# A change to a kernel

A Trainium2 kernel in raw Bass. Each change is traced through the code before it is run; then its result is given, and at the end why.

## The inputs

From the reference program:

~~~python
kernel_name = 'mk_adj_preln_d2_adj_r2_16781a'
_drawn_inputs = setup_inputs
def setup_inputs(seed: int=0):
    np.random.seed(seed)
    _w = jnp.asarray
    def _rec_inputs():
        import jax
        import jax.numpy as jnp
        _gk = jax.random.key(seed)
        x = -0.0002928 + 1 * jax.random.normal(jax.random.fold_in(_gk, 1), (4096, 256), jnp.float32)
        _a = jax.random.bernoulli(jax.random.fold_in(_gk, 2), 0.000976562, (4096, 4096))
        _af = _a.astype(jnp.float32)
        adj = _af
        return (x, adj)
    x, adj = _rec_inputs()
    def _L0_gnn_setup():
        import jax, jax.numpy as jnp
        import numpy as np
        N = 4096
        D_IN = 256
        D_OUT = 256
        NEG_BIG = -9000000000000000.0
        key = jax.random.key(seed)
        kx, ka, kw, kb, kn, ke = jax.random.split(key, 6)
        x = jax.random.normal(kx, (N, D_IN), dtype=jnp.float32)
        adj = (jax.random.uniform(ka, (N, N)) > 0.9).astype(jnp.float32)
        stdv = 1.0 / np.sqrt(D_OUT)
        weight = jax.random.uniform(kw, (D_IN, D_OUT), minval=-stdv, maxval=stdv, dtype=jnp.float32)
        bias = jax.random.uniform(kb, (D_OUT,), minval=-stdv, maxval=stdv, dtype=jnp.float32)
        node_w = jax.random.uniform(kn, (D_IN, 1), minval=-1.0, maxval=1.0, dtype=jnp.float32)
        stdv_e = 1.0 / np.sqrt(D_IN)
        edge_w = jax.random.uniform(ke, (D_IN, D_IN), minval=-stdv_e, maxval=stdv_e, dtype=jnp.float32)
        return {'x': x, 'adj': adj, 'weight': weight, 'bias': bias, 'node_w': node_w, 'edge_w': edge_w}
    _L0_gnn_all = _L0_gnn_setup()
    _L0_gnn_in = {k: v for k, v in _L0_gnn_all.items() if k in ('weight', 'bias', 'node_w', 'edge_w')}
    del _L0_gnn_all
    def _L1_gnn_setup():
        import jax, jax.numpy as jnp
        import numpy as np
        N = 4096
        DIN = 256
        DOUT = 256
        key = jax.random.key(seed)
        k1, k2, k3 = jax.random.split(key, 3)
        H_in = jax.random.normal(k1, (N, DIN), dtype=jnp.float32)
        u = jax.random.uniform(k2, (N, N), dtype=jnp.float32)
        upper = (u < 0.005).astype(jnp.float32)
        upper = jnp.triu(upper, k=1)
        A = upper + upper.T
        limit = np.sqrt(6.0 / (DIN + DOUT)).astype(np.float32)
        W = jax.random.uniform(k3, (DIN, DOUT), dtype=jnp.float32, minval=-limit, maxval=limit)
        return {'H_in': H_in, 'A': A, 'W': W}
    _L1_gnn_all = _L1_gnn_setup()
    _L1_gnn_in = {k: v for k, v in _L1_gnn_all.items() if k in ('W',)}
    del _L1_gnn_all
    return {'x': x, 'adj': adj, 'L0_gnn_weight': _L0_gnn_in['weight'], 'L0_gnn_bias': _L0_gnn_in['bias'], 'L0_gnn_node_w': _L0_gnn_in['node_w'], 'L0_gnn_edge_w': _L0_gnn_in['edge_w'], 'L1_gnn_W': _L1_gnn_in['W']}
def setup_inputs(seed=0):
    import zlib
    import numpy as np
    out = dict(_drawn_inputs(seed))
    spreads = {}
    factors = {'L0_gnn_weight': 8.0, 'L0_gnn_node_w': 8.0, 'L0_gnn_edge_w': 8.0}
    for name, (base, spread) in spreads.items():
        noise = np.random.default_rng([zlib.crc32(name.encode()), seed]).standard_normal(out[name].shape)
        drawn = base * np.exp(spread * noise) if base else spread * noise
        out[name] = jnp.asarray(drawn.astype(out[name].dtype))
    for name, factor in factors.items():
        out[name] = (out[name] * factor).astype(out[name].dtype)
    return out
~~~

## The kernel

This version passes the check below. Parts that the changes do not touch are left out, as marked.

~~~python
from contextlib import ExitStack
import concourse.bass as bass
from concourse import mybir
F32 = mybir.dt.float32
BF16 = mybir.dt.bfloat16
I32 = mybir.dt.int32
U32 = mybir.dt.uint32
ALU = mybir.AluOpType
ACT = mybir.ActivationFunctionType
AX = mybir.AxisListType
P = 128
N = 4096
D = 256
T = N // P
KC = D // P
SC = 512
NS = N // SC
NEG_BIG = -9000000000000000.0
EPS = 1e-5
RMAX = bass.bass_isa.ReduceOp.max
BLK = 256
NBLK = N // BLK
KD = 5
TOP = 16
L = TOP + 4 + 2
LO = L - KD
LC = L + LO + 1
NOWHERE = 1.0e15
BATCH = 2
NB = T // BATCH
LB = 16
CH = KD + 1
SLOTS = 6
RING = 6
LEAD = 3
ABUF = 3
GRP = 8
GROUPS = [(0, 8), (8, 16), (16, 24), (24, 30), (30, 32)]
GW = D + 1
EARLY = 8
PER_I = 6
ZTURN = 4
class Signal:
    def __init__(self, sem, per=1):
        self.sem, self.per = sem, per
    def by(self, ins):
        return ins.then_inc(self.sem, 1)
    def wait(self, eng, t, k=None):
        eng.wait_ge(self.sem, t * self.per + (self.per if k is None else k))
def edge_path(nc, flag, x, adj, w0, bias, node_w, edge_w, w1, out, table0, table1):
# ... lines 51 to 56 left out
    with ctx:
        def sb(name, shape, dt=F32):
            return ctx.enter_context(nc.sbuf_tensor(name, shape, dt))
        def bank(name):
            return ctx.enter_context(nc.psum_tensor(name, [P, SC], F32))
        def sem(name):
            return ctx.enter_context(nc.semaphore(name))
        def sig(name, per=1):
            return Signal(sem(name), per)
        X = sb("X", [P, T, D])
        G = sb("G", [P, T, GW])
        A = sb("A", [P, ABUF, N])
        AH = A[:].bitcast(BF16).rearrange("p b (n two) -> p b n two", two=2)[:, :, :, 1]
        HJ = sb("HJ", [P, SLOTS, CH, D])
        W = sb("W", [P, T, TOP + 8])
        VAL = sb("VAL", [P, T, L])
        PEN = sb("PEN", [P, T, L])
        DEG = sb("DEG", [P, T])
        CUM = sb("CUM", [P, LB, LO])
        HALF = sb("HALF", [P, T])
        NEGC = sb("NEGC", [P, T])
        NBR = sb("NBR", [P, T, CH], U32)
        ROW = sb("ROW", [P, T])
        SQ = sb("SQ", [P, T, 2])
        NATT = sb("NATT", [P, T])
        MV = sb("MV", [P, T, 2])
        VE = sb("VE", [P, GRP, 2])
# ... lines 84 to 86 left out
        RSTD = sb("RSTD", [P, T])
        NEGM = sb("NEGM", [P, T])
        DINV = sb("DINV", [P, T])
        MZ = sb("MZ", [P, KC, GW])
        EW = sb("EW", [P, KC, D])
        EWT = sb("EWT", [P, KC, D])
        W0 = sb("W0", [P, KC, D])
        W1 = sb("W1", [P, KC, D])
        BIAS = sb("BIAS", [P, D])
# ... lines 96 to 104 left out
        POW = sb("POW", [P, NBLK, P], BF16)
        C2 = sb("C2", [P, 2, BLK])
        PT = sb("PT", [P, BATCH, TOP + 2], U32)
        RES = sb("RES", [P, BATCH, TOP])
        EI = sb("EI", [P, BATCH, L], U32)
        WI = sb("WI", [P, BATCH, L], I32)
        WN = sb("WN", [P, BATCH, L], I32)
        DV = sb("DV", [P, BATCH, KD])
        PLC = sb("PLC", [P, BATCH, LO])
        LST = sb("LST", [P, LB, LC])
        DIST = sb("DIST", [P, 2, P])
        R = sb("R", [P, RING, P])
        RT = sb("RT", [P, RING, P])
        MAT = sb("MAT", [P, RING, LO])
# ... lines 119 to 121 left out
        SD = sb("SD", [P, RING, KD])
        SO = sb("SO", [P, 2])
        SM = sb("SM", [P, 2, LO])
        SR = sb("SR", [P, 2, L + 1])
        MS = sb("MS", [P, 2])
        EX = sb("EX", [P, 2, L + 1])
# ... lines 128 to 130 left out
        WE = sb("WE", [P, 2])
        DG = sb("DG", [P, 2, CH, P])
        ZT = sb("ZT", [P, 2, KC, P])
        st = sb("st", [P, 2, 6])
        HT = DG[:].rearrange("p s c n -> p (s c n)")[:, 0:4 * KC * P].rearrange("p (s c n) -> p s c n", s=4, c=KC)
        junk = sb("junk", [P, N // 2], BF16)
        YD, YS, Y2 = prod, C2, junk[:].bitcast(F32).rearrange("p (b d) -> p b d", b=4)[:, 0:2, :]
        OT = junk[:].bitcast(F32).rearrange("p (b d) -> p b d", b=4)[:, 2:4, :]
        zs = sb("zs", [P, 8])
        badm, badn = DIST[:, 0, 0:T], DIST[:, 1, 0:T]
        bC = [bank("code0"), bank("code1")]
        bL, bG, bB, bW, bZ, bO = (bank(n) for n in ("lists", "g_rows", "by_row", "at_edges", "z", "o"))
        PL = bL[:, 0:2 * LO + 1]
        BR = bB[:, 0:LO]
        WT = bW[:, 0:LO]
        PFX = bL[:, 256:256 + BATCH]
        ZROW, ZALL, ZSUM = bO[0:1, 0:P], bO[:, 264:265], bO[:, 272:273]
# ... lines 148 to 157 left out
        stored0 = [sem(f"table0_stored{i}") for i in range(T // GRP)]
        z_top, z_row, z_max, z_all, z_neg, z_exp, z_sum, z_inv, z_att = (sem(f"node_{n}") for n in ("row_max", "max_turned", "max", "max_spread", "max_negated", "exp", "sum", "inverse", "attention"))
        code, top8, cleared, found, checked = sig("coded"), sig("top8"), sig("top8_cleared"), sig("found"), sig("squares_summed", 2)
        dec = Signal(sem("decoded"), 12 + BATCH)
# ... lines 162 to 167 left out
        smask, smax, expd = sig("scores_masked", 2), sig("row_max"), sig("exponentials")
        inv, rscale = sig("row_inverse"), sig("row_scale")
        wt_ps, wedge, diag = sig("weights_at_edges"), sig("edge_weight"), sig("diagonals", CH)
        zt_ps, zt_sb, o_ps, x1, stat1, aggr1 = (sig(n) for n in ("z_product", "z_kept", "o_product", "x1", "stats1", "means1"))
        ve1, sq1, inv1, rd1, nm1 = (sig(n) for n in ("var1", "root1", "inverse1", "scale1", "negmean1"))
        h1 = sig("h1")
# ... lines 174 to 178 left out
        NGRP = T // GRP
        block = ctx.enter_context(nc.Block())
        def late(i):
            a = EARLY + PER_I * i
            return range(a, min(a + PER_I, T)) if i >= 0 else range(0)
# ... lines 184 to 193 left out
            def load(t):
                if t >= ABUF:
                    code.wait(sp, t - ABUF)
                    checked.wait(sp, t - ABUF)
                sp.dma_start(A[:, t % ABUF, :], adj_t[t]).then_inc(in_a[t % ABUF], 16)
# ... lines 199 to 216 left out
        def _(g):
# ... lines 218 to 225 left out
            def gather(t, table, sems):
                for c in range(CH):
                    g.indirect_dma_start(out=HJ[:, t % SLOTS, c, :], out_offset=None, in_=table,
                                         in_offset=bass.IndirectOffsetOnAxis(ap=NBR[:, t, c:c + 1], axis=0)).then_inc(sems[t % SLOTS], 16)
            for t in range(T):
# ... lines 231 to 233 left out
                gather(t, table0, gath)
            g.wait_ge(stored1, 16 * len(GROUPS))
            for t in range(T):
                if t < SLOTS:
# ... lines 238 to 245 left out
        def _(v):
            V = nc.vector
# ... lines 248 to 257 left out
            def v_stat(t):
                if t % GRP == 0:
                    v.wait_ge(in_x[t // GRP], 16)
                stat0.by(V.bn_stats(st[:, t % 2, :], X[:, t, :]))
                stat0.wait(v, t)
                aggr0.by(V.bn_aggr(MV[:, t, :], st[:, t % 2, :]))
            def roots0(i):
                gs = slice(i * GRP, (i + 1) * GRP)
                sq0.wait(v, i)
                rstd0.by(V.reciprocal(RSTD[:, gs], SQ0[:, i, :]))
                rstd0.wait(v, i)
                negm0.by(V.scalar_tensor_tensor(NEGM[:, gs], MV[:, gs, 0], -1.0, RSTD[:, gs], ALU.mult, ALU.mult))
            def keep_ht(t):
                turned0.wait(v, t)
                if t >= 4:
                    g_ps.wait(v, t - 4)
                ht0.by(V.tensor_copy(HT[:, t % 4].rearrange("p c n -> p (c n)"), bT[t % 2][:, 0:D]))
            def top(t):
                code.wait(v, t)
                top8.by(V.max(W[:, t, 0:8], bC[t % 2][:, 0:BLK]))
            def clear(t):
                top8.wait(v, t)
                cleared.by(V.match_replace(C2[:, t % 2, :], W[:, t, 0:8], bC[t % 2][:, 0:BLK], 0.0))
            def rest(t):
                cleared.wait(v, t)
                found.by(V.max(W[:, t, 8:16], C2[:, t % 2, :]))
            def decode(b):
                ts = slice(b * BATCH, (b + 1) * BATCH)
                ls = slice(b * BATCH % LB, b * BATCH % LB + BATCH)
                step = lambda k: dec.wait(v, b, k)
                WU = W[:, ts, :].bitcast(U32)
                found.wait(v, ts.stop - 1)
                dec.by(V.tensor_scalar(PT[:, :, 0:TOP], WU[:, :, 0:TOP], 0x7F800000, None, ALU.bitwise_and))
                step(1)
                dec.by(V.tensor_tensor(RES[:], W[:, ts, 0:TOP], PT[:, :, 0:TOP].bitcast(F32), ALU.subtract))
                step(2)
                for j in range(BATCH):
                    dec.by(V.max(W[:, b * BATCH + j, TOP:TOP + 8], RES[:, j, :]))
                step(2 + BATCH)
                dec.by(V.tensor_scalar(PT[:, :, TOP:], WU[:, :, TOP:TOP + 2], 0x7F800000, None, ALU.bitwise_and))
                step(3 + BATCH)
                dec.by(V.tensor_tensor(W[:, ts, TOP + 4:L], W[:, ts, TOP:TOP + 2], PT[:, :, TOP:].bitcast(F32), ALU.subtract))
                step(4 + BATCH)
                dec.by(V.tensor_copy(WI[:], W[:, ts, 0:L]))
                dec.by(V.tensor_scalar(EI[:], WU[:, :, 0:L], 15, 0xFF00, ALU.logical_shift_right, ALU.bitwise_and))
                dec.by(V.tensor_scalar(VAL[:, ts, :], W[:, ts, 0:L], float(BLK), None, ALU.is_ge))
                step(5 + BATCH)
                dec.by(V.tensor_scalar(WN[:], WI[:], BLK - 1, None, ALU.bitwise_and))
                step(7 + BATCH)
                dec.by(V.tensor_scalar(PEN[:, ts, :], VAL[:, ts, :], NEG_BIG, -NEG_BIG, ALU.mult, ALU.add))
                if b >= LB // BATCH:
                    listed.wait(v, (b - LB // BATCH + 1) * BATCH - 1)
                step(8 + BATCH)
                dec.by(V.scalar_tensor_tensor(LST[:, ls, 0:L], EI[:], -float(135 * BLK + N), WN[:], ALU.add, ALU.add))
                dec.by(V.reduce_sum(DEG[:, ts], VAL[:, ts, :], AX.X))
                for j in range(BATCH):
                    t = b * BATCH + j
                    ins = V.tensor_tensor_scan(CUM[:, t % LB, :], VAL[:, t, KD:L], VAL[:, t, KD:L], 0.0, ALU.add, ALU.bypass)
                ins.then_inc(count.sem, 1)
                step(10 + BATCH)
                dec.by(V.tensor_tensor(DV[:], LST[:, ls, 0:KD], VAL[:, ts, 0:KD], ALU.mult))
                count.wait(v, b)
                half.by(V.tensor_scalar(HALF[:, ts], CUM[:, ls, LO - 1], 0.5, -0.5, ALU.mult, ALU.add))
                step(12 + BATCH)
                nbrd.by(V.tensor_scalar(NBR[:, ts, 0:KD], DV[:], float(N), float(N), ALU.add, ALU.min))
            def positions(b):
                ts = slice(b * BATCH, (b + 1) * BATCH)
                ls = slice(b * BATCH % LB, b * BATCH % LB + BATCH)
                prefix.wait(v, b)
                place.by(V.tensor_tensor(PLC[:], CUM[:, ls, :], PFX.unsqueeze(2).broadcast_to([P, BATCH, LO]), ALU.add))
                half.wait(v, b)
                place.by(V.scalar_tensor_tensor(NEGC[:, ts], PFX, -1.0, HALF[:, ts], ALU.mult, ALU.subtract))
                place.wait(v, b, 1)
                place.by(V.tensor_tensor(LST[:, ls, L:L + LO], PLC[:], VAL[:, ts, KD:L], ALU.mult))
            def rows_matrix(t):
                dist.wait(v, t)
                if t >= RING:
                    wt_ps.wait(v, t - RING)
                rmat.by(V.tensor_scalar(R[:, t % RING, :], DIST[:, t % 2, :], HALF[:, t:t + 1], None, ALU.is_le))
            def matches(t):
                listed.wait(v, t)
                match.by(V.tensor_scalar(MAT[:, t % RING, :], PL[:, LO:2 * LO], par1[:], None, ALU.is_equal))
                row.by(V.tensor_copy(ROW[:, t:t + 1], PL[:, 2 * LO:]))
            def neighbours(t):
                match.wait(v, t)
                jr.by(V.tensor_tensor_reduce(out=tl[:], in0=PL[:, 0:LO], in1=MAT[:, t % RING, :], scale=1.0, scalar=0.0,
                                             op0=ALU.mult, op1=ALU.add, accum_out=js[:]))
            def last_neighbour(t):
                jr.wait(v, t)
                nbr.by(V.tensor_scalar(NBR[:, t, KD:CH], js[:], float(N), float(N), ALU.add, ALU.min))
            def edge_matrix(t, signal):
                row.wait(v, t)
                signal.by(V.tensor_scalar(RT[:, t % RING, :], col1[:], ROW[:, t:t + 1], None, ALU.is_equal))
            def direct_score(t, k):
                n = CH * t + k
                if k == 0:
                    v.wait_ge(gath[t % SLOTS], 16 * CH * (t // SLOTS + 1))
                    g_sb.wait(v, t)
                if n >= 2:
                    v.wait_ge(score.sem, n - 1)
                score.by(V.tensor_tensor_reduce(out=prod[:, n % 2], in0=G[:, t, 0:D], in1=HJ[:, t % SLOTS, k, :], scale=1.0, scalar=0.0,
                                                op0=ALU.mult, op1=ALU.add, accum_out=SD[:, t % RING, k:k + 1]))
            def edge_score(t):
                n = CH * t + KD
                gexp.wait(v, t)
                v.wait_ge(score.sem, n - 1)
                score.by(V.tensor_tensor_reduce(out=prod[:, n % 2], in0=bG[:, 0:D], in1=HJ[:, t % SLOTS, KD, :], scale=1.0, scalar=0.0,
                                                op0=ALU.mult, op1=ALU.add, accum_out=SO[:, t % 2:t % 2 + 1]))
            def place_score(t):
                score.wait(v, t)
                scm.by(V.tensor_scalar(SM[:, t % 2, :], MAT[:, t % RING, :], SO[:, t % 2:t % 2 + 1], None, ALU.mult))
            def mask(t):
                if t >= 2:
                    expd.wait(v, t - 2)
                smask.by(V.tensor_tensor(SR[:, t % 2, 0:KD], PEN[:, t, 0:KD], SD[:, t % RING, :], ALU.subtract))
                srow.wait(v, t)
                smask.by(V.tensor_tensor(SR[:, t % 2, KD:L], PEN[:, t, KD:L], BR, ALU.subtract))
            def row_max(t):
                smask.wait(v, t)
                smax.by(V.tensor_reduce(MS[:, t % 2:t % 2 + 1], SR[:, t % 2, :], AX.X, ALU.min))
            def diagonal(t, k):
                if k == 0:
                    expd.wait(v, t)
                    if t >= 2:
                        zt_ps.wait(v, t - 2)
                diag.by(V.tensor_scalar(DG[:, t % 2, k, :], ident[:], EX[:, t % 2, k:k + 1], None, ALU.mult))
            def edge_weight(t):
                wt_ps.wait(v, t)
                wedge.by(V.tensor_tensor_reduce(out=tl[:], in0=WT, in1=MAT[:, t % RING, :], scale=1.0, scalar=0.0,
                                                op0=ALU.mult, op1=ALU.add, accum_out=WE[:, t % 2:t % 2 + 1]))
            def weighted_matrix(t):
                wedge.wait(v, t)
                diag.by(V.tensor_scalar(DG[:, t % 2, KD, :], RT[:, t % RING, :], WE[:, t % 2:t % 2 + 1], None, ALU.mult))
            def inverse(t):
                expd.wait(v, t)
                inv.by(V.reciprocal(rs[:, t % 4:t % 4 + 1], es[:, t % 4:t % 4 + 1]))
            def row_scale(t):
                inv.wait(v, t)
                rscale.by(V.tensor_tensor(rsn[:, t % 2:t % 2 + 1], rs[:, t % 4:t % 4 + 1], NATT[:, t:t + 1], ALU.mult))
            def attended(t):
                o_ps.wait(v, t)
                rscale.wait(v, t)
                if t % GRP == 0:
                    xb.wait(v, t // GRP)
                x1.by(V.scalar_tensor_tensor(X[:, t, :], bO[:, 0:D], rsn[:, t % 2:t % 2 + 1], X[:, t, :], ALU.mult, ALU.add))
            def stats1(t):
                x1.wait(v, t)
                stat1.by(V.bn_stats(st[:, t % 2, :], X[:, t, :]))
            def means1(t):
                stat1.wait(v, t)
                aggr1.by(V.bn_aggr(MV[:, t, :], st[:, t % 2, :]))
            def norm_a(i):
                a, b = GROUPS[i]
                aggr1.wait(v, b - 1)
                V.tensor_scalar_add(VE[:, 0:b - a, 0], MV[:, a:b, 1], EPS)
                ve1.by(V.tensor_scalar_add(VE[:, 0:b - a, 1], DEG[:, a:b], 1.0))
            def norm_b(i):
                a, b = GROUPS[i]
                sq1.wait(v, i)
                inv1.by(V.reciprocal(RT2[:, 0:b - a], RT2[:, 0:b - a]))
                inv1.wait(v, i)
                V.tensor_copy(DINV[:, a:b], RT2[:, 0:b - a, 1])
                rd1.by(V.tensor_tensor(RSTD[:, a:b], RT2[:, 0:b - a, 0], RT2[:, 0:b - a, 1], ALU.mult))
                rd1.wait(v, i)
                nm1.by(V.scalar_tensor_tensor(NEGM[:, a:b], MV[:, a:b, 0], -1.0, RSTD[:, a:b], ALU.mult, ALU.mult))
            def variance0(i):
                aggr0.wait(v, (i + 1) * GRP - 1)
                ve0.by(V.tensor_scalar_add(VE0[:, i, :], MV[:, i * GRP:(i + 1) * GRP, 1], EPS))
            for i in range(NGRP):
                for t in range(i * GRP, (i + 1) * GRP):
                    v_stat(t)
                    if i >= 1 and t % GRP == 1:
                        roots0(i - 1)
                variance0(i)
                if i == 0:
                    v.wait_ge(m_ps, 1)
                    V.tensor_copy(MZ[:, :, 0:D], bO[:].rearrange("p (c n) -> p c n", c=KC)).then_inc(m_sb, 1)
                    for k in range(NBLK):
                        ins = V.tensor_scalar(POW[:, k, :], ident[:], float(BLK << k), None, ALU.mult)
                    ins.then_inc(c_dve, 1)
            roots0(NGRP - 1)
            for n in range(LEAD):
                top(n)
                clear(n)
                rest(n)
                if n == BATCH - 1:
                    decode(0)
                    keep_ht(0)
                    keep_ht(1)
                    positions(0)
            for t in range(2, EARLY):
                keep_ht(t)
            def add_bias(i):
                v.wait_ge(in_n, 32)
                h0.wait(v, (i + 1) * GRP - 1)
                xb.by(V.tensor_tensor(X[:, i * GRP:(i + 1) * GRP, :], X[:, i * GRP:(i + 1) * GRP, :],
                                      BIAS[:].unsqueeze(1).broadcast_to([P, GRP, D]), ALU.add))
            def node_max(i, k):
                if i == ZTURN and k == 0:
                    g_sb.wait(v, T - 1)
                    V.reduce_max(zs[:, 0:1], G[:, :, D], AX.X).then_inc(z_top, 1)
                if i == ZTURN and k == 1:
                    v.wait_ge(z_row, 1)
                    V.reduce_max(zs[0:1, 1:2], ZROW, AX.X).then_inc(z_max, 1)
                if i == ZTURN and k == 2:
                    v.wait_ge(z_all, 1)
                    V.tensor_scalar_mul(zs[:, 2:3], ZALL, -1.0).then_inc(z_neg, 1)
            def node_scale(i, k):
                if i == ZTURN + 1 and k == 0:
                    v.wait_ge(z_sum, 1)
                    V.reciprocal(zs[:, 5:6], ZSUM).then_inc(z_inv, 1)
                if i == ZTURN + 1 and k == 1:
                    v.wait_ge(z_inv, 1)
                    V.tensor_scalar_mul(NATT[:], NATT[:], zs[:, 5:6]).then_inc(z_att, 1)
                    v.wait_ge(z_att, 1)
            for i in range(T + 7):
                f, u, w, c, z = i + LEAD < T, i < T, 0 <= i - 3 < T, 0 <= i - 4 < T, 0 <= i - 6 < T
                if u:
                    rows_matrix(i)
                node_max(i, 0)
                if w:
                    direct_score(i - 3, 0)
                node_scale(i, 0)
                if w:
                    direct_score(i - 3, 1)
                if c:
                    mask(i - 4)
                if w:
                    direct_score(i - 3, 2)
                if c:
                    row_max(i - 4)
                node_max(i, 1)
                node_scale(i, 1)
                if w:
                    direct_score(i - 3, 3)
                if u:
                    matches(i)
                if w:
                    direct_score(i - 3, 4)
                if u:
                    neighbours(i)
                node_max(i, 2)
                if c:
                    diagonal(i - 4, 0)
                    diagonal(i - 4, 1)
                if u:
                    last_neighbour(i)
                    edge_matrix(i, rtm)
                if c:
                    for k in range(2, KD):
                        diagonal(i - 4, k)
                    edge_weight(i - 4)
                for t in late(i):
                    keep_ht(t)
                if i < NGRP:
                    add_bias(i)
                if f:
                    top(i + LEAD)
                if c:
                    weighted_matrix(i - 4)
                    inverse(i - 4)
                if f:
                    clear(i + LEAD)
                if w:
                    edge_score(i - 3)
                if z:
                    row_scale(i - 6)
                    attended(i - 6)
                if w:
                    place_score(i - 3)
                if f:
                    rest(i + LEAD)
                if z:
                    stats1(i - 6)
                for n, (_, b) in enumerate(GROUPS):
                    if b == i - 6:
                        norm_b(n)
                if f and (i + LEAD) % BATCH == BATCH - 1:
                    decode((i + LEAD) // BATCH)
                if z:
                    means1(i - 6)
                for n, (_, b) in enumerate(GROUPS):
                    if b == i - 5:
                        norm_a(n)
                if i % BATCH == BATCH - 1 and i + 1 < T:
                    positions((i + 1) // BATCH)
            checked.wait(v, T - 1)
            V.tensor_reduce(badn, SQ[:], AX.X, ALU.add).then_inc(end_d, 1)
            v.wait_ge(end_d, 1)
            V.tensor_tensor(badm, badn, DEG[:], ALU.not_equal).then_inc(end_d, 1)
            v.wait_ge(end_d, 2)
            V.tensor_tensor(badn, HALF[:], NEGC[:], ALU.subtract).then_inc(end_d, 1)
            v.wait_ge(end_d, 3)
            V.scalar_tensor_tensor(badn, badn, float(P - 1), badm, ALU.is_gt, ALU.max).then_inc(end_d, 1)
            v.wait_ge(end_d, 4)
            V.reduce_max(zs[:, 6:7], badn, AX.X).then_inc(end_d, 1)
            zt_ps.wait(v, T - 1)
            for t in range(T + 3):
                if t < T:
                    if t >= RING:
                        y_ps.wait(v, t - RING)
                    edge_matrix(t, rt1)
                    v.wait_ge(g1[t % SLOTS], 16 * CH * (t // SLOTS + 1))
                    if t >= 2:
                        yd.wait(v, t - 2)
                    ysum.by(V.tensor_reduce(YD[:, t % 2, :], HJ[:, t % SLOTS, 0:KD, :].rearrange("p k d -> p d k"), AX.X, ALU.add))
                if 0 <= t - 3 < T:
                    n = t - 3
                    o1_sb.wait(v, n)
                    if n >= 2:
                        v.wait_ge(stored[n % 2], 16 * (n // 2))
                    o_add.by(V.tensor_tensor(OT[:, n % 2, :], Y2[:, n % 2, :], X[:, n, :], ALU.add))
                if t < T:
                    ysum.wait(v, t)
                    y_ps.wait(v, t)
                    if t >= 2:
                        turned1.wait(v, t - 2)
                    yd.by(V.tensor_tensor(YS[:, t % 2, :], bY[t % 2][:, 0:D], YD[:, t % 2, :], ALU.add))
            v.wait_ge(end_p, 1)
            V.tensor_copy(flag[:], zs[:, 7:8]).then_inc(end_d, 1)
            v.wait_ge(end_d, 6)
        @block.scalar
        def _(a):
            S_ = nc.scalar
            def squares(t, j):
                if j == 0:
                    a.wait_ge(in_a[t % ABUF], 16 * (t // ABUF + 1))
                if 2 * t + j >= 1:
                    a.wait_ge(checked.sem, 2 * t + j)
                checked.by(S_.activation(junk[:], A[:, t % ABUF, j * (N // 2):(j + 1) * (N // 2)], ACT.Square, accum_out=SQ[:, t, j:j + 1]))
            def g_keep(t):
                g_ps.wait(a, t)
                a.wait_ge(stored0[t // GRP], 16)
                g_sb.by(S_.copy(G[:, t, :], bP[t % 2][:, 0:GW]))
            def distance(t):
                place.wait(a, t // BATCH, 2)
                if t >= 2:
                    rmat.wait(a, t - 2)
                dist.by(S_.activation(DIST[:, t % 2, :], epos[:], ACT.Abs, bias=NEGC[:, t:t + 1]))
            def exponent(t):
                smax.wait(a, t)
                if t >= 2:
                    inv.wait(a, t - 2)
                    diag.wait(a, t - 2)
                    wt_ps.wait(a, t - 2)
                expd.by(S_.activation(EX[:, t % 2, :], SR[:, t % 2, :], ACT.Exp, bias=MS[:, t % 2:t % 2 + 1], scale=-1.0, accum_out=es[:, t % 4:t % 4 + 1]))
            def keep_z(t):
                zt_ps.wait(a, t)
                if t >= 2:
                    o_ps.wait(a, t - 2)
                zt_sb.by(S_.copy(ZT[:, t % 2].rearrange("p c n -> p (c n)"), bZ[:, 0:D]))
            def next_h(t):
                for n, (b, _) in enumerate(GROUPS):
                    if b == t:
                        nm1.wait(a, n)
                h1.by(S_.activation(G[:, t, 0:D], X[:, t, :], ACT.Relu, bias=NEGM[:, t:t + 1], scale=RSTD[:, t:t + 1]))
                for b, e in GROUPS:
                    if t == e - 1:
                        h1.wait(a, t)
                        a.dma_start(t1_t[:, b:e, :], G[:, b:e, 0:D]).then_inc(stored1, 16)
            for i in range(NGRP):
                ve0.wait(a, i)
                sq0.by(S_.activation(SQ0[:, i, :], VE0[:, i, :], ACT.Sqrt))
                negm0.wait(a, i)
                for t in range(i * GRP, (i + 1) * GRP):
                    h0.by(S_.activation(G[:, t, 0:D], X[:, t, :], ACT.Relu, bias=NEGM[:, t:t + 1], scale=RSTD[:, t:t + 1]))
            for n in range(LEAD):
                squares(n, 0)
                squares(n, 1)
                if n == 1:
                    distance(0)
                    for t in range(4):
                        g_keep(t)
            for t in range(4, EARLY):
                g_keep(t)
            def node_exp(i):
                if i == ZTURN:
                    a.wait_ge(z_neg, 1)
                    S_.activation(NATT[:], G[:, :, D], ACT.Exp, bias=zs[:, 2:3], accum_out=zs[:, 3:4]).then_inc(z_exp, 1)
            made = 0
            ready = 0
            for i in range(T + 7):
                f = i + LEAD < T
                if f and i >= 3:
                    squares(i + LEAD, 0)
                if 0 <= i - 4 < T:
                    exponent(i - 4)
                if 0 <= i - 5 < T:
                    keep_z(i - 5)
                for t in late(i):
                    g_keep(t)
                node_exp(i)
                if i + 1 < T and (i + 1) % BATCH > 0:
                    distance(i + 1)
                if f and i < 3:
                    squares(i + LEAD, 0)
                if f:
                    squares(i + LEAD, 1)
                for _ in range(3 if i + LEAD >= T else 1):
                    if made < ready:
                        next_h(made)
                        made += 1
                for n, (b, e) in enumerate(GROUPS):
                    if e == i - 5:
                        while made < ready:
# ... lines 663 to 666 left out
                    if e == i - 6:
                        ready = e
                if i + 1 < T and (i + 1) % BATCH == 0:
                    distance(i + 1)
            while made < T:
# ... lines 672 to 686 left out
        def _(pe):
            MM = nc.tensor.matmul
# ... lines 689 to 694 left out
            pe.wait_ge(ewt_sb, 1)
            for k in range(KC):
                for d in range(KC):
                    mm = MM(bO[:, k * D:(k + 1) * D], EWT[:, d, k * P:(k + 1) * P], EWT[:, d, :], start=d == 0, stop=d == KC - 1)
            mm.then_inc(m_ps, 1)
            pe.wait_ge(m_sb, 1)
            pe.wait_ge(in_n, 32)
            pe.wait_ge(c_dve, 8)
            def turn0(t):
                h0.wait(pe, t)
                if t >= 2:
                    ht0.wait(pe, t - 2)
                for c in range(KC):
                    mm = nc.tensor.transpose(bT[t % 2][:, c * P:(c + 1) * P], G[:, t, c * P:(c + 1) * P], ident[:])
                turned0.by(mm)
            def product0(t):
                ht0.wait(pe, t)
                if t >= 2:
                    g_sb.wait(pe, t - 2)
                for c in range(KC):
                    mm = MM(bP[t % 2][:, 0:GW], HT[:, t % 4, c, :], MZ[:, c, :], start=c == 0, stop=c == KC - 1)
                g_ps.by(mm)
            def codes(t):
                pe.wait_ge(in_a[t % ABUF], 16 * (t // ABUF + 1))
                if t >= 2:
                    cleared.wait(pe, t - 2)
                MM(bC[t % 2][:, 0:BLK], ones_row[:], iota_row[:], start=True, stop=False)
                for k in range(NBLK):
                    mm = MM(bC[t % 2][:, 0:BLK], POW[:, k, :], AH[:, t % ABUF, k * BLK:(k + 1) * BLK], start=False, stop=k == NBLK - 1)
                code.by(mm)
            def prefixes(b):
                count.wait(pe, b)
                if b >= 1:
                    row.wait(pe, b * BATCH - 1)
                    jr.wait(pe, b * BATCH - 1)
                prefix.by(MM(PFX, below[:], CUM[:, b * BATCH % LB:b * BATCH % LB + BATCH, LO - 1], start=True, stop=True))
            def to_edges(t):
                rmat.wait(pe, t)
                place.wait(pe, t // BATCH)
                if t >= 1:
                    row.wait(pe, t - 1)
                    jr.wait(pe, t - 1)
                listed.by(MM(PL, R[:, t % RING, :], LST[:, t % LB, KD:], start=True, stop=True))
            def g_edges(t):
                g_sb.wait(pe, t)
                if t >= 1:
                    score.wait(pe, t - 1)
                gexp.by(MM(bG[:, 0:D], R[:, t % RING, :], G[:, t, 0:D], start=True, stop=True))
            def by_row(t):
                scm.wait(pe, t)
                rtm.wait(pe, t)
                if t >= 1:
                    smask.wait(pe, t - 1)
                else:
                    g_sb.wait(pe, T - 1)
                srow.by(MM(BR, RT[:, t % RING, :], SM[:, t % 2, :], start=True, stop=True))
            def to_weights(t):
                expd.wait(pe, t)
                if t >= 1:
                    wedge.wait(pe, t - 1)
                wt_ps.by(MM(WT, R[:, t % RING, :], EX[:, t % 2, KD:L], start=True, stop=True))
            def weighted(t):
                diag.wait(pe, t)
                if t >= 1:
                    zt_sb.wait(pe, t - 1)
                for d in range(KC):
                    for c in range(CH):
                        mm = MM(bZ[:, d * P:(d + 1) * P], HJ[:, t % SLOTS, c, d * P:(d + 1) * P], DG[:, t % 2, c, :], start=c == 0, stop=c == CH - 1)
                zt_ps.by(mm)
            def attended(t):
                zt_sb.wait(pe, t)
                if t == 0:
                    pe.wait_ge(z_inv, 1)
                else:
                    x1.wait(pe, t - 1)
                for d in range(KC):
                    mm = MM(bO[:, 0:D], ZT[:, t % 2, d, :], W0[:, d, :], start=d == 0, stop=d == KC - 1)
                o_ps.by(mm)
            for n in range(LEAD):
                codes(n)
                if n == BATCH - 1:
                    turn0(0)
                    turn0(1)
                    product0(0)
                    product0(1)
                    prefixes(0)
            for t in range(2, EARLY):
                turn0(t)
                product0(t)
            for i in range(T + 7):
                if 0 <= i - 5 < T:
                    weighted(i - 5)
                if i < T:
                    to_edges(i)
                for t in late(i):
                    turn0(t)
                    product0(t)
                if i == ZTURN:
                    pe.wait_ge(z_top, 1)
                    MM(ZROW, zs[:, 0:1], ident[:], start=True, stop=True).then_inc(z_row, 1)
                    pe.wait_ge(z_max, 1)
                    MM(ZALL, ones[0:1, :], zs[0:1, 1:2], start=True, stop=True).then_inc(z_all, 1)
                if i == ZTURN + 1:
                    pe.wait_ge(z_exp, 1)
                    MM(ZSUM, ones[:], zs[:, 3:4], start=True, stop=True).then_inc(z_sum, 1)
                if 0 <= i - 4 < T:
                    to_weights(i - 4)
                if 0 <= i - 3 < T:
                    g_edges(i - 3)
                if i + LEAD < T:
                    codes(i + LEAD)
                if i == ZTURN:
                    pe.wait_ge(in_w, 32)
                if 0 <= i - 5 < T:
                    attended(i - 5)
                if 0 <= i - 3 < T:
                    by_row(i - 3)
                if i % BATCH == BATCH - 1 and i + 1 < T:
                    prefixes((i + 1) // BATCH)
            def gathered_sum(t):
                s = t % SLOTS
                if t >= 2:
                    yd.wait(pe, t - 2)
                MM(bY[t % 2][:, 0:D], ident[:], G[:, t, 0:D], start=True, stop=False)
                pe.wait_ge(g1[s], 16 * CH * (t // SLOTS + 1))
                rt1.wait(pe, t)
                y_ps.by(MM(bY[t % 2][:, 0:D], RT[:, t % RING, :], HJ[:, s, KD, :], start=False, stop=True))
            def turn1(t):
                yd.wait(pe, t)
                if t >= 2:
                    y_sb.wait(pe, t - 2)
                for c in range(KC):
                    mm = nc.tensor.transpose(bT[t % 2][:, c * P:(c + 1) * P], YS[:, t % 2, c * P:(c + 1) * P], ident[:])
                turned1.by(mm)
            def convolved(t):
                y_sb.wait(pe, t)
                if t >= 2:
                    o1_sb.wait(pe, t - 2)
                for d in range(KC):
                    mm = MM(bP[t % 2][:, 0:D], ZT[:, t % 2, d, :], W1[:, d, :], start=d == 0, stop=d == KC - 1)
                o1_ps.by(mm)
            h1.wait(pe, T - 1)
            for t in range(T + 2):
                if t < T:
                    gathered_sum(t)
                if 0 <= t - 1 < T:
                    turn1(t - 1)
                if 0 <= t - 2 < T:
                    convolved(t - 2)
class Chain:
    def __init__(self, sem, per=0, base=0):
        self.sem, self.per, self.base, self.n = sem, per, base, 0
    def done(self, ins):
        self.n += 1
        ins.then_inc(self.sem, 1)
    def at(self, turn, k):
        return turn * self.per + (self.base + k)
    def link(self, eng, turn, ins):
        self.done(ins)
        eng.wait_ge(self.sem, self.at(turn, self.n))
def general_path(nc, flag, x, adj, w0, bias, node_w, edge_w, w1, out, table):
    adj_t = adj.rearrange("(t p) n -> t p n", p=P)
    table_t = table.rearrange("(t p) d -> t p d", p=P)
    out_t = out.rearrange("(t p) d -> t p d", p=P)
    with ExitStack() as ctx:
        def sb(name, shape, dt=F32):
            return ctx.enter_context(nc.sbuf_tensor("general_" + name, shape, dt))
        def ps(name):
            return ctx.enter_context(nc.psum_tensor("general_" + name, [P, SC], F32))
        def sem(name):
            return ctx.enter_context(nc.semaphore(name))
        X = sb("X", [P, T, D])
        QT = sb("QT", [P, KC, N])
        SUP = sb("SUP", [P, T, D])
        AT = sb("AT", [P, N])
        S = sb("S", [P, N])
        PT = sb("PT", [P, 2, SC])
        W0 = sb("W0", [P, KC, D])
        EW = sb("EW", [P, KC, D])
        W1 = sb("W1", [P, KC, D])
        NW = sb("NW", [P, KC])
        BIAS = sb("BIAS", [P, D])
        ident = sb("ident", [P, P])
        xc = sb("xc", [P, D])
        hn = sb("hn", [P, D])
        hT = sb("hT", [P, KC, P])
        qs = sb("qs", [P, KC, P])
        tmp = sb("tmp", [P, SC])
        Z = sb("Z", [P, T])
        NATT = sb("NATT", [P, T])
        DI = sb("DI", [P, T])
        sm = sb("sm", [P, 16])
        c1 = lambda i: sm[:, i:i + 1]
        psS = [ps(f"psS{i}") for i in range(2)]
        psT = [ps(f"psT{i}") for i in range(2)]
        psQ, psO, psZ = ps("psQ"), ps("psO"), ps("psZ")
        g_in = sem("g_inputs")
        g_adj = sem("g_adj")
        g_id = sem("g_identity")
        g_tab = sem("g_table")
        g_back = sem("g_table_back")
        g_out = sem("g_out")
        g_pool = sem("g_pool")
        dsem = [sem(f"g_dve{i}") for i in range(4)]
        asem = [sem(f"g_act{i}") for i in range(4)]
        psem = [sem(f"g_pe{i}") for i in range(4)]
        D1, D2, D3 = 10, 45, 3
        A1, A2, A3 = 3, 11, 9
        P1, P2, P3 = 2, 17, 18
        block = ctx.enter_context(nc.Block())
        def layernorm(v, ch, t, src, act_sem, act_at):
            ch.link(v, t, nc.vector.tensor_scalar_mul(xc[:], src, 1.0))
            ch.link(v, t, nc.vector.reduce_sum(c1(0), xc[:], AX.X))
            ch.link(v, t, nc.vector.tensor_scalar_mul(c1(1), c1(0), -1.0 / D))
            ch.link(v, t, nc.vector.tensor_scalar_add(xc[:], xc[:], c1(1)))
            ch.link(v, t, nc.vector.tensor_tensor_reduce(out=tmp[:, 0:D], in0=xc[:], in1=xc[:], scale=1.0, scalar=0.0,
                                                         op0=ALU.mult, op1=ALU.add, accum_out=c1(2)))
            ch.link(v, t, nc.vector.tensor_scalar(c1(3), c1(2), 1.0 / D, EPS, ALU.mult, ALU.add))
            v.wait_ge(act_sem, act_at)
            ch.link(v, t, nc.vector.reciprocal(c1(5), c1(4)))
            ch.link(v, t, nc.vector.tensor_scalar(hn[:], xc[:], c1(5), 0.0, ALU.mult, ALU.max))
        @block.sync
        def _(sp):
            wanted = sp.value_load(flag[0:1, 0:1])
# ... lines 919 to 946 left out
        def _(g):
            wanted = g.value_load(flag[0:1, 0:1])
            with g.If(wanted > 0):
                g.memset(ident[:], 0.0).then_inc(g_id, 1)
                g.wait_ge(g_id, 1)
                g.affine_select(out=ident[:], in_=ident[:], compare_op=ALU.not_equal, fill=1.0, base=0,
                                pattern=[[-1, P]], channel_multiplier=1).then_inc(g_id, 1)
                g.wait_ge(dsem[1], 1)
                g.partition_all_reduce(c1(7), c1(6), P, bass.bass_isa.ReduceOp.max).then_inc(g_pool, 1)
                g.wait_ge(asem[1], 1)
                g.partition_all_reduce(c1(10), c1(9), P, bass.bass_isa.ReduceOp.add).then_inc(g_pool, 1)
            g.nop()
# ... lines 959 to 1057 left out
                def turn(src):
                    for c in range(KC):
                        mm = nc.tensor.transpose(psT[0][:, c * P:(c + 1) * P], src[:, c * P:(c + 1) * P], ident[:])
                    return mm
# ... lines 1062 to 1074 left out
                def transposes(src, g):
                    for k in range(SC // P):
                        b = g * (SC // P) + k
                        mm = nc.tensor.transpose(psT[g % 2][:, k * P:(k + 1) * P], src[:, b * P:(b + 1) * P], ident[:])
                    return mm
                def products(g):
                    for k in range(SC // P):
                        b = g * (SC // P) + k
                        mm = nc.tensor.matmul(psO[:, 0:D], PT[:, g % 2, k * P:(k + 1) * P], SUP[:, b, :], start=b == 0, stop=b == T - 1)
                    return mm
# ... lines 1085 to 1123 left out
def build(nc, x, adj, w0, bias, node_w, edge_w, w1, out):
    with nc.sbuf_tensor("flag", [P, 1], I32) as flag:
        table0 = nc.dram_tensor("h0_rows", [N + 1, D], F32, kind="Internal").ap()
        table1 = nc.dram_tensor("h1_rows", [N + 1, D], F32, kind="Internal").ap()
        edge_path(nc, flag, x, adj, w0, bias, node_w, edge_w, w1, out, table0, table1)
        general_path(nc, flag, x, adj, w0, bias, node_w, edge_w, w1, out, table1[0:N, :])
_INS = ["x", "adj", "L0_gnn_weight", "L0_gnn_bias", "L0_gnn_node_w", "L0_gnn_edge_w", "L1_gnn_W"]
def kernel(**inputs):
# ... lines 1132 to 1137 left out
    for name in _INS:
        a = _np.ascontiguousarray(inputs[name])
        arrays[f"in_{name}_dram"] = a
        args.append(nc.dram_tensor(f"in_{name}_dram", a.shape, _mybir.dt.from_np(a.dtype), kind="ExternalInput").ap())
    args.append(nc.dram_tensor("out_0_dram", (N, D), _mybir.dt.float32, kind="ExternalOutput").ap())
# ... lines 1143 to 1146 left out
~~~

## The check

Each version is built for the chip and then run in the instruction-level simulator with its race detector on. The run must end, and the outputs must be finite and agree with the reference within bounds. A version can fail by a data race, a semaphore race, a deadlock, NaN or inf, wrong values, a read of memory that it has not written, or a refusal by the build. The simulator fills memory that was never written with NaN and refuses most reads of bytes that still belong to an earlier tile.

## Change 1, to the kernel above

~~~diff
--- before.py
+++ after.py
@@ -474,73 +474,77 @@
                 f, u, w, c, z = i + LEAD < T, i < T, 0 <= i - 3 < T, 0 <= i - 4 < T, 0 <= i - 6 < T
                 if u:
                     rows_matrix(i)
+                for t in late(i):
+                    keep_ht(t)
                 node_max(i, 0)
+                node_scale(i, 0)
                 if w:
                     direct_score(i - 3, 0)
-                node_scale(i, 0)
+                node_scale(i, 1)
+                if c:
+                    mask(i - 4)
+                if z:
+                    row_scale(i - 6)
                 if w:
                     direct_score(i - 3, 1)
                 if c:
-                    mask(i - 4)
-                if w:
-                    direct_score(i - 3, 2)
-                if c:
                     row_max(i - 4)
                 node_max(i, 1)
-                node_scale(i, 1)
-                if w:
-                    direct_score(i - 3, 3)
+                if z:
+                    attended(i - 6)
                 if u:
                     matches(i)
                 if w:
-                    direct_score(i - 3, 4)
+                    direct_score(i - 3, 2)
+                node_max(i, 2)
                 if u:
                     neighbours(i)
-                node_max(i, 2)
-                if c:
-                    diagonal(i - 4, 0)
-                    diagonal(i - 4, 1)
+                if w:
+                    direct_score(i - 3, 3)
                 if u:
                     last_neighbour(i)
                     edge_matrix(i, rtm)
                 if c:
-                    for k in range(2, KD):
-                        diagonal(i - 4, k)
+                    diagonal(i - 4, 0)
+                    diagonal(i - 4, 1)
+                if w:
+                    direct_score(i - 3, 4)
+                if c:
+                    diagonal(i - 4, 2)
+                if w:
+                    edge_score(i - 3)
+                if c:
+                    diagonal(i - 4, 3)
+                    diagonal(i - 4, 4)
+                if w:
+                    place_score(i - 3)
+                if c:
                     edge_weight(i - 4)
-                for t in late(i):
-                    keep_ht(t)
+                    inverse(i - 4)
                 if i < NGRP:
                     add_bias(i)
+                if z:
+                    stats1(i - 6)
+                if c:
+                    weighted_matrix(i - 4)
                 if f:
                     top(i + LEAD)
-                if c:
-                    weighted_matrix(i - 4)
-                    inverse(i - 4)
+                if z:
+                    means1(i - 6)
                 if f:
                     clear(i + LEAD)
-                if w:
-                    edge_score(i - 3)
-                if z:
-                    row_scale(i - 6)
-                    attended(i - 6)
-                if w:
-                    place_score(i - 3)
+                if i % BATCH == BATCH - 1 and i + 1 < T:
+                    positions((i + 1) // BATCH)
+                for n, (_, b) in enumerate(GROUPS):
+                    if b == i - 5:
+                        norm_a(n)
                 if f:
                     rest(i + LEAD)
-                if z:
-                    stats1(i - 6)
                 for n, (_, b) in enumerate(GROUPS):
                     if b == i - 6:
                         norm_b(n)
                 if f and (i + LEAD) % BATCH == BATCH - 1:
                     decode((i + LEAD) // BATCH)
-                if z:
-                    means1(i - 6)
-                for n, (_, b) in enumerate(GROUPS):
-                    if b == i - 5:
-                        norm_a(n)
-                if i % BATCH == BATCH - 1 and i + 1 < T:
-                    positions((i + 1) // BATCH)
             checked.wait(v, T - 1)
             V.tensor_reduce(badn, SQ[:], AX.X, ALU.add).then_inc(end_d, 1)
             v.wait_ge(end_d, 1)
@@ -797,20 +801,20 @@
                 if i == ZTURN + 1:
                     pe.wait_ge(z_exp, 1)
                     MM(ZSUM, ones[:], zs[:, 3:4], start=True, stop=True).then_inc(z_sum, 1)
+                if 0 <= i - 3 < T:
+                    g_edges(i - 3)
                 if 0 <= i - 4 < T:
                     to_weights(i - 4)
-                if 0 <= i - 3 < T:
-                    g_edges(i - 3)
                 if i + LEAD < T:
                     codes(i + LEAD)
                 if i == ZTURN:
                     pe.wait_ge(in_w, 32)
+                if i % BATCH == BATCH - 1 and i + 1 < T:
+                    prefixes((i + 1) // BATCH)
+                if 0 <= i - 3 < T:
+                    by_row(i - 3)
                 if 0 <= i - 5 < T:
                     attended(i - 5)
-                if 0 <= i - 3 < T:
-                    by_row(i - 3)
-                if i % BATCH == BATCH - 1 and i + 1 < T:
-                    prefixes((i + 1) // BATCH)
             def gathered_sum(t):
                 s = t % SLOTS
                 if t >= 2:
~~~

### Trace

1. Hunk 1, vector loop:
   - `keep_ht` over `late(i)` moves to just after `rows_matrix` (HT/DG, bT).
   - Both `node_scale` parts move before direct scores 0 and 1 (zs, bO, NATT).
   - `row_scale` and `attended` move up (rsn, bO, X).
   - `neighbours`, direct scores and diagonals interleave (tl, js, prod, SD, DG).
   - `edge_score` and `place_score` now precede `edge_weight` (bG, SO, SM, bW).
   - `stats1` and `means1` move up, then `positions` and `norm_a` before `rest` (st, MV, PFX, LST, VE).

   Hunk 2, PE loop: `g_edges` goes before `to_weights` (bG, bW); `prefixes` then `by_row` go before `attended` (bL, bB, bO). No semaphore or shape changes.

2. Can early `keep_ht` stall? `late(0)` is 8..13, `late(3)` is 26..31, `late(4)` is empty. At i=0 it waits for `turned0`; PE reaches turn0(8) after to_edges(0), which needs rmat(0), already issued on the vector queue. product0 needs `g_sb.wait(pe, t - 2)`, and ACT's `g_keep` in `late(i)` precedes its distance and squares of i<3. At i=3 squares(6,0) comes first, needing code(3) and checked(3) from earlier turns. No cycle.

3. HT aliases DG. Do diagonals overwrite HT while product0 reads? diagonal(0,0) waits expd(0), which needs smax(0), smask(0) and srow(0); by_row(0) has `g_sb.wait(pe, T - 1)`. That line closes it.

4. Node softmax, i=4. Vector raises z_top after g_sb(31). PE reaches it after to_edges(4). It then waits z_max, raised after mask(0), direct scores 0 and 1 and row_max(0). mask(0) needs srow(0), from PE turn 3. z_all then feeds `node_max(i, 2)`, after matches(4), whose to_edges(4) was already issued. At i=5, `node_scale(i, 0)` needs z_sum; PE gets there after weighted(0), whose six diag increments come from turn 4, and to_edges(5), whose rmat is already issued. z_exp is from ACT turn 4. NATT is scaled with `v.wait_ge(z_att, 1)` before row_scale(0) at i=6.

5. Early `attended(i - 6)`. At i=6 o_ps(0) comes from PE turn 5, whose last calls are by_row(2) and attended(0). These need scm(2), zt_sb(0) and z_inv, all reachable from vector turn 5. In general PE turn i-1 needs only vector work of turn i-1. Is bO overwritten during the vector read? PE `x1.wait(pe, t - 1)` blocks it. row_scale reads rs[(i-6)%4], inverse writes rs[(i-4)%4], and `inv.wait(v, t)` covers the read.

6. PE swap. `g_edges(i - 3)` waits score(i-4), complete in the previous vector turn. edge_score(i-3) therefore gets gexp before the vector queue reaches wt_ps(i-4). to_weights(i-4) waits expd(i-4) and wedge(i-5). ACT's exponent(i-4) needs smax(i-4), early in the vector turn. R[t%6] is refilled only after wt_ps(t), still issued later than g_edges(t).

7. `prefixes` before `by_row`: at i=3, prefixes(2) needs count(2) from decode(2) in vector turn 2, and row(3), jr(3), which precede edge_score there. None needs by_row(0); mask(0) runs in turn 4. codes(6) before it needs cleared(4). positions(2) follows place_score, so scm is already issued too. Could PFX hit readers of PL in bL? `row.wait` and `jr.wait` close the PL reads; to_edges(4) waits place(2). At i=31 both are skipped.

8. Scratch reuse. tl is written by neighbours and edge_weight, with `jr.wait(v, t)` between and wedge waited before the next turn. prod keeps its increment order n=6t+k, so `score.wait` of n-1 still covers n-2. SD is read by mask(i-4) after place_score(i-4) waited score. SM[t%2] is rewritten by place_score(i-3) after mask(i-4) waited srow(i-4), which covers by_row(i-5). Each tile's six diag increments remain contiguous per tile.

9. Are x1→stats1→means1→norm_a still waited? `x1.wait`, `stat1.wait` and `aggr1.wait(v, b - 1)` travel with the calls. For group (30,32), means1(31) and norm_a(4) are both at i=37, in that order; norm_b(4) is at i=38. norm_b(3) at 36 waits sq1(3) before VE is rewritten at 37. positions runs at odd i, decode at even i, so LST and PLC order is kept.

10. The aliases bT and bP are left out (partly left out: kernel). g_edges(0) keeps its place after product0(31), whose `ht0.wait` covers the last bT read, and to_weights(0) still follows expd(0).

11. No fault found. The riskiest access is the early read of bO in `attended`, closed by `o_ps.wait(v, t)` on one side and `x1.wait(pe, t - 1)` on the other. The forecast is a pass, with leftover doubt about the unseen gather waits and bank aliases.

Verdict before the run: it passes the check (chance of passing: 90 in 100).

### Result

The version passed the check.

## Why change 1 passed

A near version deadlocked:

~~~text
DeadlockException: Deadlock detected!
simulate(): machine quiescent with 5 timeline(s) still parked — deadlock:
  Core 0: PE waits for DVE, DVE waits for PE.
  The program has branches, so an instruction said to be still to come may never run.
  Core 0: PE is stuck at I-6090 (EventSemaphore, just before kernel.py:719): h0T_kept (Sem126) is 26 and must be >= 27. DVE I-1946 (TensorCopy, kernel.py:274) would add 1, but comes 5 instructions after I-1940, where DVE is stuck; 5 more instructions would add to it.
[cut]
~~~

From that version to this one:

~~~diff
--- before.py
+++ after.py
@@ -475,4 +475,6 @@
                 if u:
                     rows_matrix(i)
+                for t in late(i):
+                    keep_ht(t)
                 node_max(i, 0)
                 node_scale(i, 0)
@@ -520,6 +522,4 @@
                     edge_weight(i - 4)
                     inverse(i - 4)
-                for t in late(i):
-                    keep_ht(t)
                 if i < NGRP:
                     add_bias(i)
~~~

The easiest place to break is turn i=3. It is the only turn with both a non-empty `late(i)` (26..31) and an `edge_score`, for tile 0.

On PE, the late `turn0`/`product0` calls come before `g_edges(i - 3)`. `product0(26)` executes `ht0.wait(pe, t)`, which needs 27. `edge_score(0)` executes `gexp.wait(v, t)`, which only `g_edges(0)` satisfies. The vector queue must therefore issue `keep_ht(26)` to `keep_ht(31)` before `edge_score(0)`. The moved `for t in late(i): keep_ht(t)`, just after `rows_matrix`, does that.

The near version left that loop after `inverse(i - 4)`, below the already advanced `edge_score`. Its run stopped with `h0T_kept` at 26 against 27. The missing TensorCopy lay behind the DVE stall at I-1940, with five more to follow: exactly the six copies for 26..31. The printed part of the message says only that DVE waits for PE; by the code, the one PE signal still missing ahead of those copies is `gexp` for tile 0.

In the kernel before the change, `keep_ht` also preceded `edge_score`. The rule comes from the code's in-order queues and its waits, and the message agrees: an increment must not sit behind a wait that needs the increment's own consumer.

A chip run of either version: not run.

The trace in hindsight. The forecast was right. 

Step 2 decided it, asking whether the early `keep_ht` could stall and finding no cycle. It looked only at what the early loop waits for. It did not say that the loop must precede `edge_score`. Step 6 followed `gexp` without noting that PE's late `product0` calls stand before `g_edges` at i=3. The protecting order was therefore only partly named. Step 11 chose bO in `attended` as the riskiest access, while the near run broke at h0T_kept.

The pass settles, for the simulator, the doubts about gather waits and bank aliases. Step 10 rested on left-out lines for bT and bP.

To carry over. When a consumer with a cross-engine wait moves earlier in one queue, list everything the other engine issues before the signal it needs, and check that every increment those instructions wait for still precedes the moved wait, in the turns where both blocks are active.
